# A change to a kernel

A Trainium2 kernel in Tile. Each change is traced through the code before it is run; then its result is given, and at the end why.

## The inputs

The reference program's inputs, by name, type and shape:

~~~text
x: float32 [16, 128, 256]
ctx_512: float32 [16, 128, 128]
itok_BxS2xS_0_7: int32 [16, 128, 128]
L0_attn_Wq: float32 [256, 256]
L0_attn_bq: float32 [256]
L0_attn_Wk: float32 [256, 256]
L0_attn_bk: float32 [256]
L0_attn_Wv: float32 [256, 256]
L0_attn_bv: float32 [256]
L0_attn_Wo: float32 [256, 256]
L0_attn_bo: float32 [256]
L0_xattn_proj_in: float32 [8, 512, 256]
L0_xattn_proj_out: float32 [8, 256, 512]
L0_ffn_weight: float32 [256, 256]
~~~

## The kernel

This version passes the check below.

~~~python
from contextlib import ExitStack
import concourse.bass as bass
import concourse.tile as tile
from concourse import mybir
from concourse.bass import ts
from concourse.masks import make_identity
from concourse._compat import with_exitstack
F32 = mybir.dt.float32
BF16 = mybir.dt.bfloat16
I32 = mybir.dt.int32
AF = mybir.ActivationFunctionType
ALU = mybir.AluOpType
AX = mybir.AxisListType
P = 128
MASKED = -1e30
TAKEN = -3e38
MAGIC = 12582912.0
def view(ap, offset, dims):
    return bass.AP(ap.tensor, ap.offset + offset, [ap.ap[0], *dims])
@with_exitstack
def decoder_kernel(ctx: ExitStack, tc: tile.TileContext, i: dict, out: bass.AP):
    nc = tc.nc
    NB, S, D = 16, 128, 256
    NH, DH, TOPK = 16, 16, 32
    E, DFF = 8, 512
    TB = 2
    T = TB * S
    NT = NB // TB
    DC = D // P
    FC = DFF // P
    HC = NH // DC
    NQ = S // 16
    SCALE = 1.0 / (DH ** 0.5)
    const = ctx.enter_context(tc.tile_pool(name="const", bufs=1))
    wts = ctx.enter_context(tc.tile_pool(name="wts", bufs=1))
    b1 = ctx.enter_context(tc.tile_pool(name="b1", bufs=1))
    b2 = ctx.enter_context(tc.tile_pool(name="b2", bufs=2))
    b3 = ctx.enter_context(tc.tile_pool(name="b3", bufs=3))
    PS = bass.MemoryType.PSUM
    ps = ctx.enter_context(tc.tile_pool(name="ps", bufs=4, space=PS))
    psh = ctx.enter_context(tc.tile_pool(name="psh", bufs=2, space=PS))
    pso = ctx.enter_context(tc.tile_pool(name="pso", bufs=2, space=PS))
    def psum(name, dtype=F32):
        return ps.tile([P, 512], dtype, tag="ps", name=name)
    tc.keep_in_program_order(nc.scalar.preload_act_table_set("natural_log_exp_and_others"))
    def load(t):
        xT = b2.tile([P, DC, T], F32, tag="xT", name=f"xT{t}")
        nc.sync.dma_start(xT, i["xT"][:, ts(t, T)].rearrange("(c p) s -> p c s", p=P))
        x = b2.tile([P, TB, D], F32, tag="x", name=f"x{t}")
        nc.sync.dma_start(x, i["x"][ts(t, T), :].rearrange("(b p) d -> p b d", p=P))
        return xT, x
    def load_gates(t):
        w = b2.tile([P, TB, S], F32, tag="ctx", name=f"ctx{t}")
        nc.sync.dma_start(w, i["ctx_512"][ts(t, TB)].rearrange("b k s -> k b s"))
        n = b2.tile([P, TB, S], I32, tag="tok", name=f"tok{t}")
        nc.sync.dma_start(n, i["itok"][ts(t, TB)].rearrange("b k s -> k b s"))
        return w, n
    def weight(name):
        w = wts.tile([P, DC, D], F32, tag=name, name=name)
        nc.sync.dma_start(w, i[name].rearrange("(c p) o -> p c o", p=P))
        return w
    wqT, wkT = weight("WqT"), weight("WkT")
    loaded = load(0)
    wvT = weight("WvT")
    bq = const.tile([P, DC], F32, name="bq")
    bk = const.tile([P, DC], F32, name="bk")
    nc.scalar.dma_start(bq, i["bq"])
    nc.scalar.dma_start(bk, i["bk"])
    bv = const.tile([P, D], F32, name="bv")
    bo = const.tile([P, D], F32, name="bo")
    nc.scalar.dma_start(bv, i["bv"].partition_broadcast(P))
    nc.scalar.dma_start(bo, i["bo"].partition_broadcast(P))
    woT = weight("WoT")
    gates = load_gates(0)
    hada = wts.tile([P, P], F32, name="hada")
    nc.sync.dma_start(hada, i["hada"][0:P, 0:P])
    wf = weight("Wf")
    w_in = wts.tile([P, E, DC, DFF], F32, name="w_in")
    w_out = wts.tile([P, E, FC, D], F32, name="w_out")
    for e in range(E):
        nc.sync.dma_start(w_in[:, e], i["w_in"][e].rearrange("(c p) d -> p c d", p=P))
        nc.sync.dma_start(w_out[:, e], i["w_out"][e].rearrange("(c p) d -> p c d", p=P))
    ident = const.tile([P, P], F32, name="ident")
    make_identity(nc, ident)
    ident16 = const.tile([P, P], BF16, name="ident16")
    nc.vector.tensor_copy(ident16, ident)
    cm8 = const.tile([P, HC, 16], F32, name="cm8")
    nc.gpsimd.memset(cm8, 0.0)
    nc.gpsimd.affine_select(
        out=cm8, in_=cm8, compare_op=ALU.is_ge, fill=MASKED, base=0, pattern=[[-16, HC], [-1, 16]], channel_multiplier=1
    )
    nc.gpsimd.affine_select(
        out=cm8, in_=cm8, compare_op=ALU.is_ge, fill=0.0, base=0, pattern=[[-16, HC], [0, 16]], channel_multiplier=1
    )
    cmask = const.tile([P, 16], F32, name="cmask")
    nc.vector.tensor_reduce(cmask, cm8.rearrange("p h k -> p k h"), AX.X, ALU.add)
    def zeroed(shape, n, name):
        got = []
        for k in range(n):
            z = const.tile(shape, F32, name=f"{name}{k}")
            nc.any.memset(z, 0.0)
            got.append(z)
        return got
    qblks = zeroed([P, TB, NQ, HC, 16], 2, "qblk")
    vms = zeroed([P, NH, 64], 2 * TB, "vm")
    wks = zeroed([P, 768], 3, "wk")
    exs = zeroed([P, 768], 2, "ex")
    pTs = zeroed([P, HC, S], 2, "pT")
    def room(n):
        return 64 * n if n < 4 else 256 + 128 * (n - 4)
    def keys(n):
        return slice(room(n), room(n) + 16 * (n + 1))
    def layernorm(dst, src, name):
        mv = b2.tile([P, TB, 2], F32, tag="mv", name=f"mv_{name}")
        for b in range(TB):
            st = b2.tile([P, 6], F32, tag="st", name=f"st_{name}_{b}")
            nc.vector.bn_stats(st, src[:, b])
            nc.vector.bn_aggr(mv[:, b], st)
        var = b2.tile([P, TB], F32, tag="var", name=f"var_{name}")
        nc.gpsimd.tensor_scalar(var, mv[:, :, 1], 1e-5, None, ALU.add)
        rstd = b2.tile([P, TB], F32, tag="rstd", name=f"rstd_{name}")
        nc.scalar.activation(rstd, var, AF.Ln)
        nc.scalar.activation(rstd, rstd, AF.Exp, scale=-0.5)
        nc.gpsimd.tensor_tensor(var, var, rstd, ALU.mult)
        nc.gpsimd.tensor_tensor(var, var, rstd, ALU.mult)
        nc.gpsimd.tensor_scalar(var, var, -0.5, 1.5, ALU.mult, ALU.add)
        nc.gpsimd.tensor_tensor(rstd, rstd, var, ALU.mult)
        for b in range(TB):
            nc.vector.tensor_scalar(
                dst[:, b], src[:, b], mv[:, b, 0:1], rstd[:, b : b + 1], ALU.subtract, ALU.mult
            )
    def queries_keys(t, c, xT):
        pp = psum(f"pqk{t}_{c}").rearrange("p (w s) -> p w s", w=2)
        for j, w in enumerate((wqT, wkT)):
            for cc in range(DC):
                nc.tensor.matmul(
                    pp[:, j], w[:, cc, ts(c, P)], xT[:, cc], start=cc == 0, stop=cc == DC - 1
                )
        qT = b2.tile([P, TB, S], F32, tag="qT", name=f"qT{t}_{c}")
        nc.scalar.activation(
            qT, pp[:, 0].rearrange("p (b s) -> p b s", b=TB), AF.Identity, bias=bq[:, c : c + 1]
        )
        kT = b3.tile([P, TB, S], F32, tag="kT", name=f"kT{t}_{c}")
        nc.scalar.activation(
            kT, pp[:, 1].rearrange("p (b s) -> p b s", b=TB), AF.Identity, bias=bk[:, c : c + 1]
        )
        qblk = qblks[(t * DC + c) % len(qblks)]
        for h in range(HC):
            nc.sync.dma_start(
                qblk[ts(h, DH), :, :, h].rearrange("p b m q -> p (b m) q"),
                qT[ts(h, DH)].rearrange("p b (m q) -> p (b m) q", q=16),
            )
        return qblk, kT
    def values(t, xT, x):
        for b in range(TB):
            pv = psum(f"pv{t}_{b}")
            for c in range(DC):
                nc.tensor.matmul(pv[:, :D], xT[:, c, ts(b, S)], wvT[:, c], start=c == 0, stop=c == DC - 1)
            vm = vms[(t * TB + b) % len(vms)]
            nc.vector.tensor_tensor(
                view(vm, 0, [[256, 4], [80, 4], [1, DH]]),
                pv[:, :D].rearrange("p (g h d) -> p g h d", g=4, h=4),
                bv.rearrange("p (g h d) -> p g h d", g=4, h=4),
                ALU.add,
            )
            nc.gpsimd.tensor_tensor(x[:, b], x[:, b], bo, ALU.add)
    def attn_scores(n, qblk, kT, b):
        hi, lo = psum(f"psh{n}"), psum(f"psl{n}")
        for m in range(NQ):
            dst = hi[:, ts(m - 4, 128)] if m >= 4 else lo[:, ts(m, 64)]
            nc.tensor.matmul(
                dst, qblk[:, b, m].rearrange("p h q -> p (h q)"), kT[:, b, : 128 if m >= 4 else 64], start=True, stop=True
            )
        sc = b3.tile([P, 768], F32, tag="sc", name=f"sc{n}")
        nc.scalar.copy(sc[:, 256:768], hi)
        nc.scalar.copy(sc[:, 0:256], lo[:, :256])
        for start, step in ((0, 80), (320, 144)):
            d = view(sc, start, [[step, 4], [1, 16]])
            nc.gpsimd.tensor_tensor(d, d, cmask.unsqueeze(1).to_broadcast([P, 4, 16]), ALU.add)
        return sc
    def attn_weights(n, sc):
        wk, ex = wks[n % len(wks)], exs[n % len(exs)]
        m8 = b2.tile([P, NQ, TOPK], F32, tag="m8", name=f"m8{n}")
        nb = b2.tile([P, NQ], F32, tag="nb", name=f"nb{n}")
        z = b2.tile([P, NQ], F32, tag="z", name=f"z{n}")
        for r in range(TOPK // 8):
            left = wk if r else sc
            for m in range(0 if r == 0 else 2, NQ):
                nc.vector.max(m8[:, m, ts(r, 8)], left[:, keys(m)])
            if r == 0:
                nc.vector.tensor_scalar(nb, m8[:, :, 0], -SCALE, None, ALU.mult)
                for m in range(NQ):
                    nc.scalar.activation(
                        ex[:, keys(m)], sc[:, keys(m)], AF.Exp, bias=nb[:, m : m + 1], scale=SCALE,
                        accum_out=z[:, m : m + 1] if m < 2 else None,
                    )
            for m in range(2, NQ):
                nc.vector.match_replace(wk[:, keys(m)], m8[:, m, ts(r, 8)], left[:, keys(m)], TAKEN)
        d8 = b2.tile([P, NQ - 2, TOPK], F32, tag="d8", name=f"d8{n}")
        nc.gpsimd.tensor_tensor(
            d8, m8[:, 2:], m8[:, 2:, 0:1].to_broadcast([P, NQ - 2, TOPK]), ALU.subtract
        )
        nc.scalar.activation(d8, d8, AF.Exp, scale=SCALE)
        nc.vector.tensor_reduce(z[:, 2:], d8, AX.X, ALU.add)
        rz = b2.tile([P, NQ], F32, tag="rz", name=f"rz{n}")
        nc.vector.reciprocal(rz, z)
        for m in range(2, NQ):
            nc.vector.tensor_scalar(
                wk[:, keys(m)], wk[:, keys(m)], TAKEN, rz[:, m : m + 1], ALU.is_equal, ALU.mult
            )
        nc.gpsimd.tensor_tensor(
            wk[:, 0:128].rearrange("p (m k) -> p m k", m=2),
            ex[:, 0:128].rearrange("p (m k) -> p m k", m=2),
            rz[:, 0:2].unsqueeze(2).to_broadcast([P, 2, 64]),
            ALU.mult,
        )
        nc.gpsimd.tensor_tensor(wk[:, 128:768], wk[:, 128:768], ex[:, 128:768], ALU.mult)
        return wk
    def attn_apply(n, p, vm, oT, c, b):
        hi, lo = psum(f"pth{n}"), psum(f"ptl{n}")
        for m in range(4):
            nc.tensor.transpose(lo[0:64, ts(m, P)], p[:, room(m) : room(m) + 64], ident)
        for m in range(4, NQ):
            nc.tensor.transpose(hi[:, ts(m - 4, P)], p[:, room(m) : room(m) + 128], ident)
        pT = pTs[n % len(pTs)]
        nc.scalar.copy(
            view(pT[0:64], 0, [[16, 4], [S, HC], [1, 16]]),
            lo[0:64].rearrange("p (m h q) -> p m h q", m=4, h=HC),
        )
        nc.scalar.copy(
            view(pT, 64, [[16, 4], [S, HC], [1, 16]]), hi.rearrange("p (m h q) -> p m h q", m=4, h=HC)
        )
        av = psum(f"pav{n}")
        for k in range(4):
            for g in range(2):
                h = 4 * g + k
                nc.tensor.matmul(
                    av[ts(g, 64), :S], vm[:, c * HC + h], pT[:, h], start=k == 0, stop=k == 3
                )
        nc.scalar.copy(oT[:, c, ts(b, S)], av[:, :S])
    def attn_end(t, oT, x, at):
        r = b1.tile([P, TB, D], F32, tag="r", name=f"r1_{t}")
        py = psum(f"py{t}").rearrange("p (b d) -> p b d", b=TB)
        for b in range(TB):
            for c in range(DC):
                nc.tensor.matmul(py[:, b], oT[:, c, ts(b, S)], woT[:, c], start=c == 0, stop=c == DC - 1)
        nc.vector.tensor_tensor(r, py, x, ALU.add)
        x1 = b2.tile([P, TB, D], F32, tag="x1", name=f"x1_{t}")
        layernorm(x1, r, f"a{t}")
        x1T = b2.tile([P, DC, T], F32, tag="x1T", name=f"x1T{t}")
        pt = psum(f"px1{t}")
        for b in range(TB):
            for c in range(DC):
                nc.tensor.transpose(pt[:, ts(c * TB + b, P)], x1[:, b, ts(c, P)], ident)
        nc.scalar.copy(x1T.rearrange("p c s -> p (c s)"), pt)
        at.update(x1=x1, x1T=x1T)
    def token_gates(t, w, tok):
        tf = b1.tile([P, TB, S], F32, tag="tf", name=f"tf{t}")
        nc.gpsimd.tensor_copy(tf, tok)
        pg = psum(f"pg{t}")
        for b in range(TB):
            nc.tensor.transpose(pg[:, ts(b, S)], w[:, b], ident)
            nc.tensor.transpose(pg[:, ts(TB + b, S)], tf[:, b], ident)
        wt = b1.tile([P, 2, TB, S], F32, tag="wt", name=f"wt{t}")
        nc.scalar.copy(wt.rearrange("p a b s -> p (a b s)"), pg)
        gate = b2.tile([P, TB, E], F32, tag="gate", name=f"gate{t}")
        for b in range(TB):
            for e in range(E):
                junk = b2.tile([P, S], F32, tag="junk", name=f"junk{t}_{b}_{e}")
                nc.vector.scalar_tensor_tensor(
                    junk, wt[:, 1, b], float(e), wt[:, 0, b], ALU.is_equal, ALU.mult,
                    accum_out=gate[:, b, e : e + 1],
                )
        return gate
    def experts(t, x1, x1T, gate, at):
        acc = b2.tile([P, TB, D], F32, tag="acc", name=f"acc{t}")
        def down(e, hT):
            po = pso.tile([P, TB, D], F32, tag="po", name=f"po{t}_{e}")
            for b in range(TB):
                for f in range(FC):
                    nc.tensor.matmul(
                        po[:, b], hT[:, f, ts(b, S)], w_out[:, e, f], start=f == 0, stop=f == FC - 1
                    )
                nc.vector.scalar_tensor_tensor(
                    acc[:, b], po[:, b], gate[:, b, e : e + 1], (acc if e else x1)[:, b], ALU.mult, ALU.add
                )
        waiting = None
        for e in range(E):
            hT = b2.tile([P, FC, T], F32, tag="hT", name=f"hT{t}_{e}")
            for k in range(FC // 2):
                ph = psh.tile([P, 2, T], F32, tag="ph", name=f"ph{t}_{e}_{k}")
                for f in range(2):
                    for c in range(DC):
                        nc.tensor.matmul(
                            ph[:, f], w_in[:, e, c, ts(2 * k + f, P)], x1T[:, c], start=c == 0, stop=c == DC - 1
                        )
                nc.scalar.activation(hT[:, ts(k, 2)], ph, AF.Relu)
            if waiting:
                down(*waiting)
            waiting = (e, hT)
            yield HEAVY
        down(*waiting)
        at.update(acc=acc)
    wfT = wts.tile([P, DC, D], BF16, name="wfT")
    wfs = wts.tile([P, D], F32, name="wfs")
    def ternary():
        for c in range(DC):
            s = b2.tile([P, 1], F32, tag="ws", name=f"ws{c}")
            nc.vector.tensor_reduce(s, wf[:, c], AX.X, ALU.add, apply_absolute_value=True)
            nc.vector.tensor_scalar(s, s, 1.0 / D, 1e-5, ALU.mult, ALU.max)
            rs = b2.tile([P, 1], F32, tag="wrs", name=f"wrs{c}")
            nc.vector.reciprocal(rs, s)
            up = b1.tile([P, D], F32, tag="t1", name=f"wup{c}")
            nc.vector.tensor_scalar(up, wf[:, c], rs, 0.5, ALU.mult, ALU.is_gt)
            lo = b1.tile([P, D], F32, tag="t2", name=f"wlo{c}")
            nc.vector.tensor_scalar(lo, wf[:, c], rs, -0.5, ALU.mult, ALU.is_lt)
            tern = b1.tile([P, D], BF16, tag="tern", name=f"tern{c}")
            nc.vector.tensor_tensor(tern, up, lo, ALU.subtract)
            pt = psum(f"pwf{c}", BF16)
            for k in range(DC):
                nc.tensor.transpose(pt[:, ts(k, P)], tern[:, ts(k, P)], ident16)
            nc.scalar.copy(wfT[:, :, ts(c, P)], pt[:, :D].rearrange("p (c s) -> p c s", c=DC))
            pw = psum(f"pws{c}")
            nc.tensor.matmul(pw[:, :P], s.to_broadcast([P, P]), ident, start=True, stop=True)
            nc.scalar.copy(wfs[:, ts(c, P)], pw[:, :P])
    def ffn(t, acc):
        x2 = b1.tile([P, TB, D], F32, tag="x2", name=f"x2_{t}")
        layernorm(x2, acc, f"e{t}")
        sd = b1.tile([P, TB, DC, P], F32, tag="t1", name=f"sd{t}")
        for c, op in enumerate((ALU.add, ALU.subtract)):
            nc.gpsimd.tensor_tensor(sd[:, :, c], x2[:, :, 0:P], x2[:, :, P:D], op)
        yield LIGHT
        pt = psum(f"psd{t}")
        for b in range(TB):
            for c in range(DC):
                nc.tensor.transpose(pt[:, ts(b * DC + c, P)], sd[:, b, c], ident)
        sdT = b1.tile([P, TB, DC, P], F32, tag="t2", name=f"sdT{t}")
        nc.scalar.copy(sdT.rearrange("p b c s -> p (b c s)"), pt)
        px = psum(f"pxh{t}")
        for b in range(TB):
            for c in range(DC):
                nc.tensor.matmul(px[:, ts(b * DC + c, P)], sdT[:, b, c], hada, start=True, stop=True)
        xh = b1.tile([P, TB, D], F32, tag="xh", name=f"xh{t}")
        nc.scalar.copy(xh.rearrange("p b d -> p (b d)"), px)
        yield LIGHT
        s = b2.tile([P, TB], F32, tag="qs", name=f"qs{t}")
        nc.vector.tensor_reduce(s, xh, AX.X, ALU.max, apply_absolute_value=True)
        nc.vector.tensor_scalar(s, s, 1e-5, 1.0 / 7.0, ALU.max, ALU.mult)
        rs = b2.tile([P, TB], F32, tag="qrs", name=f"qrs{t}")
        nc.vector.reciprocal(rs, s)
        q = b1.tile([P, TB, D], F32, tag="t1", name=f"q{t}")
        for b in range(TB):
            nc.vector.tensor_scalar(q[:, b], xh[:, b], rs[:, b : b + 1], MAGIC, ALU.mult, ALU.add)
        nc.vector.tensor_scalar(q, q, MAGIC, 7.0, ALU.subtract, ALU.min)
        qi = b1.tile([P, TB, D], BF16, tag="qi", name=f"qi{t}")
        nc.vector.tensor_scalar(qi, q, -8.0, None, ALU.max)
        yield LIGHT
        pq = psum(f"pq{t}", BF16)
        for b in range(TB):
            for c in range(DC):
                nc.tensor.transpose(pq[:, ts(b * DC + c, P)], qi[:, b, ts(c, P)], ident16)
        qT = b1.tile([P, TB, DC, P], BF16, tag="qiT", name=f"qiT{t}")
        nc.scalar.copy(qT.rearrange("p b c s -> p (b c s)"), pq)
        pf = psum(f"pf{t}").rearrange("p (b d) -> p b d", b=TB)
        y = b1.tile([P, TB, D], F32, tag="t2", name=f"y{t}")
        for b in range(TB):
            for c in range(DC):
                nc.tensor.matmul(pf[:, b], qT[:, b, c], wfT[:, c], start=c == 0, stop=c == DC - 1)
            nc.vector.scalar_tensor_tensor(y[:, b], pf[:, b], s[:, b : b + 1], wfs, ALU.mult, ALU.mult)
        nc.gpsimd.tensor_tensor(x2, y, x2, ALU.add)
        yield LIGHT
        layernorm(y, x2, f"f{t}")
        nc.sync.dma_start(out[ts(t, T), :].rearrange("(b p) d -> p b d", p=P), y)
        yield LIGHT
    LIGHT, HEAVY = 1, 6
    STEPS = 5 * LIGHT + E * HEAVY
    def rest(t, at, gate_inputs):
        gate = token_gates(t, *gate_inputs)
        yield from experts(t, at["x1"], at["x1T"], gate, at)
        yield from ffn(t, at["acc"])
    PER_T = DC * TB
    UNITS = NT * PER_T
    LAG = 2
    inputs, qk, outs, scores = {0: loaded}, {}, {}, {}
    gate_inputs = {0: gates}
    def project(k):
        t, c = divmod(k, DC)
        if t == NT:
            return
        qk[k] = queries_keys(t, c, inputs[t][0])
        if c == 0:
            values(t, *inputs[t])
        if c == DC - 1 and t + 1 < NT:
            inputs[t + 1] = load(t + 1)
            gate_inputs[t + 1] = load_gates(t + 1)
    def score(u):
        if u < UNITS:
            scores[u] = attn_scores(u, *qk[u // TB], u % TB)
    def apply(u, p):
        t, (c, b) = u // PER_T, divmod(u % PER_T, TB)
        attn_apply(u, p, vms[(t * TB + b) % len(vms)], outs[t], c, b)
        if u % PER_T == PER_T - 1:
            at = {}
            attn_end(t, outs[t], inputs[t][1], at)
            todo.append(rest(t, at, gate_inputs[t]))
    def steps():
        while todo:
            yield from todo.pop(0)
    todo = []
    work = steps()
    project(0)
    score(0)
    last = None
    done = 0
    for u in range(UNITS):
        t, n = divmod(u, PER_T)
        if n == 0:
            outs[t] = b2.tile([P, DC, T], F32, tag="oT", name=f"oT{t}")
        if u % TB == 0:
            project(u // TB + 1)
        score(u + 1)
        p = attn_weights(u, scores.pop(u))
        if last:
            apply(*last)
        last = (u, p)
        if u == PER_T - 1:
            ternary()
        while done * PER_T < STEPS * (u + 1 - PER_T - LAG):
            done += next(work)
    apply(*last)
    for _ in work:
        pass
def kernel(**inputs):
    import numpy as np
    import concourse.bacc as bacc
    from concourse.bass_utils import run_bass_kernel_spmd
    a = {k: np.asarray(v) for k, v in inputs.items()}
    D, P_ = 256, 128
    x = a["x"].reshape(-1, D)
    h = np.array([[1.0]])
    while h.shape[0] < D:
        h = np.block([[h, h], [h, -h]])
    laid = {
        "x": x,
        "xT": x.T,
        "ctx_512": a["ctx_512"],
        "itok": a["itok_BxS2xS_0_7"],
        "WqT": a["L0_attn_Wq"].T,
        "WkT": a["L0_attn_Wk"].T,
        "WvT": a["L0_attn_Wv"].T,
        "WoT": a["L0_attn_Wo"].T,
        "bq": a["L0_attn_bq"].reshape(2, P_).T,
        "bk": a["L0_attn_bk"].reshape(2, P_).T,
        "bv": a["L0_attn_bv"],
        "bo": a["L0_attn_bo"],
        "w_in": a["L0_xattn_proj_in"].transpose(0, 2, 1),
        "w_out": a["L0_xattn_proj_out"].transpose(0, 2, 1),
        "Wf": a["L0_ffn_weight"],
        "hada": (h / np.sqrt(D)).astype(np.float32),
    }
    nc = bacc.Bacc("TRN2", target_bir_lowering=False, num_devices=1)
    arrays, args = {}, {}
    for name, v in laid.items():
        v = np.ascontiguousarray(v)
        arrays[f"in_{name}"] = v
        args[name] = nc.dram_tensor(f"in_{name}", v.shape, mybir.dt.from_np(v.dtype), kind="ExternalInput").ap()
    out = nc.dram_tensor("out_y", x.shape, F32, kind="ExternalOutput").ap()
    with tile.TileContext(nc) as tc:
        decoder_kernel(tc, args, out)
    r = run_bass_kernel_spmd(nc, [arrays], core_ids=[0])
    return r.results[0]["out_y"].reshape(a["x"].shape)
~~~

## The check

Each version is built for the chip and then run in the instruction-level simulator with its race detector on. The run must end, and the outputs must be finite and agree with the reference within bounds. A version can fail by a data race, a semaphore race, a deadlock, NaN or inf, wrong values, a read of memory that it has not written, or a refusal by the build. The simulator fills memory that was never written with NaN and refuses most reads of bytes that still belong to an earlier tile. Tile gives a tile its slot at its first write; tiles of one tag take their slots in the order in which the code first writes them, while other ready work may be reordered; a deadlock over slots is found when the kernel is built.

## Change 1, to the kernel above

~~~diff
--- before.py
+++ after.py
@@ -23,9 +23,11 @@
     NB, S, D = 16, 128, 256
     NH, DH, TOPK = 16, 16, 32
     E, DFF = 8, 512
-    TB = 2
+    SIZES = (1, 1, 2, 2, 2, 2, 2, 2, 2)
+    FIRST = [sum(SIZES[:t]) for t in range(len(SIZES))]
+    NT = len(SIZES)
+    TB = max(SIZES)
     T = TB * S
-    NT = NB // TB
     DC = D // P
     FC = DFF // P
     HC = NH // DC
@@ -43,47 +45,59 @@
     def psum(name, dtype=F32):
         return ps.tile([P, 512], dtype, tag="ps", name=name)
     tc.keep_in_program_order(nc.scalar.preload_act_table_set("natural_log_exp_and_others"))
-    def load(t):
+    def load(t, q):
+        n, toks = SIZES[t], slice(FIRST[t] * S, (FIRST[t] + SIZES[t]) * S)
         xT = b2.tile([P, DC, T], F32, tag="xT", name=f"xT{t}")
-        nc.sync.dma_start(xT, i["xT"][:, ts(t, T)].rearrange("(c p) s -> p c s", p=P))
+        q.dma_start(xT[:, :, : n * S], i["xT"][:, toks].rearrange("(c p) s -> p c s", p=P))
         x = b2.tile([P, TB, D], F32, tag="x", name=f"x{t}")
-        nc.sync.dma_start(x, i["x"][ts(t, T), :].rearrange("(b p) d -> p b d", p=P))
+        nc.sync.dma_start(x[:, :n], i["x"][toks, :].rearrange("(b p) d -> p b d", p=P))
         return xT, x
     def load_gates(t):
+        n, bs = SIZES[t], slice(FIRST[t], FIRST[t] + SIZES[t])
         w = b2.tile([P, TB, S], F32, tag="ctx", name=f"ctx{t}")
-        nc.sync.dma_start(w, i["ctx_512"][ts(t, TB)].rearrange("b k s -> k b s"))
-        n = b2.tile([P, TB, S], I32, tag="tok", name=f"tok{t}")
-        nc.sync.dma_start(n, i["itok"][ts(t, TB)].rearrange("b k s -> k b s"))
-        return w, n
-    def weight(name):
+        nc.sync.dma_start(w[:, :n], i["ctx_512"][bs].rearrange("b k s -> k b s"))
+        k = b2.tile([P, TB, S], I32, tag="tok", name=f"tok{t}")
+        nc.sync.dma_start(k[:, :n], i["itok"][bs].rearrange("b k s -> k b s"))
+        return w, k
+    def weight(name, loads):
         w = wts.tile([P, DC, D], F32, tag=name, name=name)
-        nc.sync.dma_start(w, i[name].rearrange("(c p) o -> p c o", p=P))
+        src = i[name].rearrange("(c p) o -> p c o", p=P)
+        for q, cols in loads:
+            q.dma_start(w[:, :, cols], src[:, :, cols])
         return w
-    wqT, wkT = weight("WqT"), weight("WkT")
-    loaded = load(0)
-    wvT = weight("WvT")
     bq = const.tile([P, DC], F32, name="bq")
     bk = const.tile([P, DC], F32, name="bk")
+    wqT = weight("WqT", [(nc.sync, ts(0, P))])
+    wkT = weight("WkT", [(nc.scalar, ts(0, P))])
     nc.scalar.dma_start(bq, i["bq"])
     nc.scalar.dma_start(bk, i["bk"])
+    loaded = load(0, nc.sync)
+    for w, name in ((wqT, "WqT"), (wkT, "WkT")):
+        nc.sync.dma_start(w[:, :, ts(1, P)], i[name].rearrange("(c p) o -> p c o", p=P)[:, :, ts(1, P)])
+    wvT = weight("WvT", [(nc.sync, slice(0, D))])
     bv = const.tile([P, D], F32, name="bv")
     bo = const.tile([P, D], F32, name="bo")
     nc.scalar.dma_start(bv, i["bv"].partition_broadcast(P))
     nc.scalar.dma_start(bo, i["bo"].partition_broadcast(P))
-    woT = weight("WoT")
-    gates = load_gates(0)
+    next_loaded = load(1, nc.sync)
+    woT = weight("WoT", [(nc.sync, slice(0, D))])
+    gates0 = load_gates(0)
     hada = wts.tile([P, P], F32, name="hada")
-    nc.sync.dma_start(hada, i["hada"][0:P, 0:P])
-    wf = weight("Wf")
+    wf = wts.tile([P, DC, D], F32, tag="Wf", name="Wf")
     w_in = wts.tile([P, E, DC, DFF], F32, name="w_in")
     w_out = wts.tile([P, E, FC, D], F32, name="w_out")
-    for e in range(E):
-        nc.sync.dma_start(w_in[:, e], i["w_in"][e].rearrange("(c p) d -> p c d", p=P))
-        nc.sync.dma_start(w_out[:, e], i["w_out"][e].rearrange("(c p) d -> p c d", p=P))
-    ident = const.tile([P, P], F32, name="ident")
-    make_identity(nc, ident)
-    ident16 = const.tile([P, P], BF16, name="ident16")
-    nc.vector.tensor_copy(ident16, ident)
+    def load_experts(es):
+        for e in es:
+            nc.sync.dma_start(w_in[:, e], i["w_in"][e].rearrange("(c p) d -> p c d", p=P))
+            nc.sync.dma_start(w_out[:, e], i["w_out"][e].rearrange("(c p) d -> p c d", p=P))
+    load_experts(range(0, 3))
+    hmask = const.tile([P, HC], F32, name="hmask")
+    nc.gpsimd.memset(hmask, 1.0)
+    for base, step in ((0, 1), (DH - 1, -1)):
+        nc.gpsimd.affine_select(
+            out=hmask, in_=hmask, compare_op=ALU.is_ge, fill=0.0, base=base, pattern=[[-DH * step, HC]],
+            channel_multiplier=step,
+        )
     cm8 = const.tile([P, HC, 16], F32, name="cm8")
     nc.gpsimd.memset(cm8, 0.0)
     nc.gpsimd.affine_select(
@@ -94,71 +108,89 @@
     )
     cmask = const.tile([P, 16], F32, name="cmask")
     nc.vector.tensor_reduce(cmask, cm8.rearrange("p h k -> p k h"), AX.X, ALU.add)
-    def zeroed(shape, n, name):
-        got = []
-        for k in range(n):
-            z = const.tile(shape, F32, name=f"{name}{k}")
-            nc.any.memset(z, 0.0)
-            got.append(z)
-        return got
-    qblks = zeroed([P, TB, NQ, HC, 16], 2, "qblk")
-    vms = zeroed([P, NH, 64], 2 * TB, "vm")
-    wks = zeroed([P, 768], 3, "wk")
-    exs = zeroed([P, 768], 2, "ex")
-    pTs = zeroed([P, HC, S], 2, "pT")
+    ident = const.tile([P, P], F32, name="ident")
+    make_identity(nc, ident)
+    ident16 = const.tile([P, P], BF16, name="ident16")
+    nc.gpsimd.tensor_copy(ident16, ident)
+    def buffers(shape, n, name):
+        return [const.tile(shape, F32, name=f"{name}{k}") for k in range(n)]
+    wks = buffers([P, 768], 3, "wk")
+    exs = buffers([P, 768], 2, "ex")
+    pTs = buffers([P, HC, S], 2, "pT")
+    vms = buffers([P, NH, 64], 4, "vm")
+    qblks = buffers([P, TB, NQ, HC, 16], 2, "qblk")
+    for eng, z in (
+        (nc.vector, wks[0]), (nc.scalar, exs[0]), (nc.gpsimd, vms[0]), (nc.gpsimd, wks[1]), (nc.gpsimd, exs[1]),
+        (nc.gpsimd, pTs[0]), (nc.gpsimd, vms[1]), (nc.gpsimd, pTs[1]), (nc.gpsimd, wks[2]),
+        (nc.gpsimd, qblks[0][:, 1]), (nc.gpsimd, qblks[1][:, 1]), (nc.gpsimd, vms[2]), (nc.gpsimd, vms[3]),
+    ):
+        if eng is nc.scalar:
+            eng.activation(z, wqT[:, 0, 0:1].to_broadcast(z.shape), AF.Copy, scale=0.0)
+        else:
+            eng.memset(z, 0.0)
     def room(n):
         return 64 * n if n < 4 else 256 + 128 * (n - 4)
     def keys(n):
         return slice(room(n), room(n) + 16 * (n + 1))
     def layernorm(dst, src, name):
+        n = src.shape[1]
         mv = b2.tile([P, TB, 2], F32, tag="mv", name=f"mv_{name}")
-        for b in range(TB):
+        for b in range(n):
             st = b2.tile([P, 6], F32, tag="st", name=f"st_{name}_{b}")
             nc.vector.bn_stats(st, src[:, b])
             nc.vector.bn_aggr(mv[:, b], st)
-        var = b2.tile([P, TB], F32, tag="var", name=f"var_{name}")
-        nc.gpsimd.tensor_scalar(var, mv[:, :, 1], 1e-5, None, ALU.add)
-        rstd = b2.tile([P, TB], F32, tag="rstd", name=f"rstd_{name}")
+        var = b2.tile([P, TB], F32, tag="var", name=f"var_{name}")[:, :n]
+        nc.gpsimd.tensor_scalar(var, mv[:, :n, 1], 1e-5, None, ALU.add)
+        rstd = b2.tile([P, TB], F32, tag="rstd", name=f"rstd_{name}")[:, :n]
         nc.scalar.activation(rstd, var, AF.Ln)
         nc.scalar.activation(rstd, rstd, AF.Exp, scale=-0.5)
         nc.gpsimd.tensor_tensor(var, var, rstd, ALU.mult)
         nc.gpsimd.tensor_tensor(var, var, rstd, ALU.mult)
         nc.gpsimd.tensor_scalar(var, var, -0.5, 1.5, ALU.mult, ALU.add)
         nc.gpsimd.tensor_tensor(rstd, rstd, var, ALU.mult)
-        for b in range(TB):
+        for b in range(n):
             nc.vector.tensor_scalar(
                 dst[:, b], src[:, b], mv[:, b, 0:1], rstd[:, b : b + 1], ALU.subtract, ALU.mult
             )
     def queries_keys(t, c, xT):
+        n = SIZES[t]
         pp = psum(f"pqk{t}_{c}").rearrange("p (w s) -> p w s", w=2)
         for j, w in enumerate((wqT, wkT)):
             for cc in range(DC):
                 nc.tensor.matmul(
-                    pp[:, j], w[:, cc, ts(c, P)], xT[:, cc], start=cc == 0, stop=cc == DC - 1
+                    pp[:, j, : n * S], w[:, cc, ts(c, P)], xT[:, cc, : n * S], start=cc == 0, stop=cc == DC - 1
                 )
-        qT = b2.tile([P, TB, S], F32, tag="qT", name=f"qT{t}_{c}")
+        kT = b3.tile([P, TB, S], F32, tag="kT", name=f"kT{t}_{c}")
+        qblk = qblks[(t * DC + c) % len(qblks)]
+        ins = None
+        if t == 0:
+            for h in range(HC):
+                nc.vector.tensor_scalar(
+                    qblk[:, 0, :, h], pp[:, 0, :S].rearrange("p (m q) -> p m q", q=16), bq[:, c : c + 1],
+                    hmask[:, h : h + 1], ALU.add, ALU.mult,
+                )
+        else:
+            qT = b2.tile([P, TB, S], F32, tag="qT", name=f"qT{t}_{c}")
+            nc.scalar.activation(
+                qT[:, :n], pp[:, 0, : n * S].rearrange("p (b s) -> p b s", b=n), AF.Identity, bias=bq[:, c : c + 1]
+            )
         nc.scalar.activation(
-            qT, pp[:, 0].rearrange("p (b s) -> p b s", b=TB), AF.Identity, bias=bq[:, c : c + 1]
+            kT[:, :n], pp[:, 1, : n * S].rearrange("p (b s) -> p b s", b=n), AF.Identity, bias=bk[:, c : c + 1]
         )
-        kT = b3.tile([P, TB, S], F32, tag="kT", name=f"kT{t}_{c}")
-        nc.scalar.activation(
-            kT, pp[:, 1].rearrange("p (b s) -> p b s", b=TB), AF.Identity, bias=bk[:, c : c + 1]
-        )
-        qblk = qblks[(t * DC + c) % len(qblks)]
-        for h in range(HC):
-            nc.sync.dma_start(
-                qblk[ts(h, DH), :, :, h].rearrange("p b m q -> p (b m) q"),
-                qT[ts(h, DH)].rearrange("p b (m q) -> p (b m) q", q=16),
-            )
-        return qblk, kT
+        if t:
+            for h in range(HC):
+                ins = nc.sync.dma_start(
+                    qblk[ts(h, DH), :n, :, h].rearrange("p b m q -> p (b m) q"),
+                    qT[ts(h, DH), :n].rearrange("p b (m q) -> p (b m) q", q=16),
+                )
+        return qblk, kT, ins
     def values(t, xT, x):
-        for b in range(TB):
+        for b in range(SIZES[t]):
             pv = psum(f"pv{t}_{b}")
             for c in range(DC):
                 nc.tensor.matmul(pv[:, :D], xT[:, c, ts(b, S)], wvT[:, c], start=c == 0, stop=c == DC - 1)
-            vm = vms[(t * TB + b) % len(vms)]
             nc.vector.tensor_tensor(
-                view(vm, 0, [[256, 4], [80, 4], [1, DH]]),
+                view(vms[(FIRST[t] + b) % len(vms)], 0, [[256, 4], [80, 4], [1, DH]]),
                 pv[:, :D].rearrange("p (g h d) -> p g h d", g=4, h=4),
                 bv.rearrange("p (g h d) -> p g h d", g=4, h=4),
                 ALU.add,
@@ -196,6 +228,7 @@
                     )
             for m in range(2, NQ):
                 nc.vector.match_replace(wk[:, keys(m)], m8[:, m, ts(r, 8)], left[:, keys(m)], TAKEN)
+            yield
         d8 = b2.tile([P, NQ - 2, TOPK], F32, tag="d8", name=f"d8{n}")
         nc.gpsimd.tensor_tensor(
             d8, m8[:, 2:], m8[:, 2:, 0:1].to_broadcast([P, NQ - 2, TOPK]), ALU.subtract
@@ -215,8 +248,9 @@
             ALU.mult,
         )
         nc.gpsimd.tensor_tensor(wk[:, 128:768], wk[:, 128:768], ex[:, 128:768], ALU.mult)
-        return wk
-    def attn_apply(n, p, vm, oT, c, b):
+        yield
+    def attn_apply(n, vm, oT, c, b):
+        p = wks[n % len(wks)]
         hi, lo = psum(f"pth{n}"), psum(f"ptl{n}")
         for m in range(4):
             nc.tensor.transpose(lo[0:64, ts(m, P)], p[:, room(m) : room(m) + 64], ident)
@@ -238,52 +272,62 @@
                     av[ts(g, 64), :S], vm[:, c * HC + h], pT[:, h], start=k == 0, stop=k == 3
                 )
         nc.scalar.copy(oT[:, c, ts(b, S)], av[:, :S])
-    def attn_end(t, oT, x, at):
+    def attn_end(t, oT, x):
+        n = SIZES[t]
         r = b1.tile([P, TB, D], F32, tag="r", name=f"r1_{t}")
         py = psum(f"py{t}").rearrange("p (b d) -> p b d", b=TB)
-        for b in range(TB):
+        for b in range(n):
             for c in range(DC):
                 nc.tensor.matmul(py[:, b], oT[:, c, ts(b, S)], woT[:, c], start=c == 0, stop=c == DC - 1)
-        nc.vector.tensor_tensor(r, py, x, ALU.add)
+        nc.vector.tensor_tensor(r[:, :n], py[:, :n], x[:, :n], ALU.add)
         x1 = b2.tile([P, TB, D], F32, tag="x1", name=f"x1_{t}")
-        layernorm(x1, r, f"a{t}")
+        layernorm(x1[:, :n], r[:, :n], f"a{t}")
+        return x1
+    def transposed(t, x1):
+        n = SIZES[t]
         x1T = b2.tile([P, DC, T], F32, tag="x1T", name=f"x1T{t}")
-        pt = psum(f"px1{t}")
-        for b in range(TB):
-            for c in range(DC):
-                nc.tensor.transpose(pt[:, ts(c * TB + b, P)], x1[:, b, ts(c, P)], ident)
-        nc.scalar.copy(x1T.rearrange("p c s -> p (c s)"), pt)
-        at.update(x1=x1, x1T=x1T)
-    def token_gates(t, w, tok):
+        pt = psum(f"px1{t}").rearrange("p (c s) -> p c s", c=DC)
+        for b in range(n):
+            for c in range(DC):
+                nc.tensor.transpose(pt[:, c, ts(b, S)], x1[:, b, ts(c, P)], ident)
+        nc.scalar.copy(x1T[:, :, : n * S], pt[:, :, : n * S])
+        return x1T
+    gates = {}
+    def token_gates(t):
+        n, (w, tok) = SIZES[t], gate_inputs.pop(t)
         tf = b1.tile([P, TB, S], F32, tag="tf", name=f"tf{t}")
-        nc.gpsimd.tensor_copy(tf, tok)
-        pg = psum(f"pg{t}")
-        for b in range(TB):
-            nc.tensor.transpose(pg[:, ts(b, S)], w[:, b], ident)
-            nc.tensor.transpose(pg[:, ts(TB + b, S)], tf[:, b], ident)
+        nc.gpsimd.tensor_copy(tf[:, :n], tok[:, :n])
+        pg = psum(f"pg{t}").rearrange("p (a b s) -> p a b s", a=2, b=TB)
+        for b in range(n):
+            nc.tensor.transpose(pg[:, 0, b], w[:, b], ident)
+            nc.tensor.transpose(pg[:, 1, b], tf[:, b], ident)
         wt = b1.tile([P, 2, TB, S], F32, tag="wt", name=f"wt{t}")
-        nc.scalar.copy(wt.rearrange("p a b s -> p (a b s)"), pg)
-        gate = b2.tile([P, TB, E], F32, tag="gate", name=f"gate{t}")
-        for b in range(TB):
-            for e in range(E):
+        nc.scalar.copy(wt[:, :, :n], pg[:, :, :n])
+        gates[t] = gate = b2.tile([P, TB, E], F32, tag="gate", name=f"gate{t}")
+        yield
+        for e in range(E):
+            for b in range(n):
                 junk = b2.tile([P, S], F32, tag="junk", name=f"junk{t}_{b}_{e}")
                 nc.vector.scalar_tensor_tensor(
                     junk, wt[:, 1, b], float(e), wt[:, 0, b], ALU.is_equal, ALU.mult,
                     accum_out=gate[:, b, e : e + 1],
                 )
-        return gate
-    def experts(t, x1, x1T, gate, at):
-        acc = b2.tile([P, TB, D], F32, tag="acc", name=f"acc{t}")
+            if e % 2:
+                yield
+    def experts(t, x1, x1T, acc):
+        n = SIZES[t]
+        up_cost, down_cost = 0.2 + 0.8 * n, 1.8
         def down(e, hT):
             po = pso.tile([P, TB, D], F32, tag="po", name=f"po{t}_{e}")
-            for b in range(TB):
+            for b in range(n):
                 for f in range(FC):
                     nc.tensor.matmul(
                         po[:, b], hT[:, f, ts(b, S)], w_out[:, e, f], start=f == 0, stop=f == FC - 1
                     )
                 nc.vector.scalar_tensor_tensor(
-                    acc[:, b], po[:, b], gate[:, b, e : e + 1], (acc if e else x1)[:, b], ALU.mult, ALU.add
+                    acc[:, b], po[:, b], gates[t][:, b, e : e + 1], (acc if e else x1)[:, b], ALU.mult, ALU.add
                 )
+                yield down_cost
         waiting = None
         for e in range(E):
             hT = b2.tile([P, FC, T], F32, tag="hT", name=f"hT{t}_{e}")
@@ -292,18 +336,23 @@
                 for f in range(2):
                     for c in range(DC):
                         nc.tensor.matmul(
-                            ph[:, f], w_in[:, e, c, ts(2 * k + f, P)], x1T[:, c], start=c == 0, stop=c == DC - 1
+                            ph[:, f, : n * S], w_in[:, e, c, ts(2 * k + f, P)], x1T[:, c, : n * S],
+                            start=c == 0, stop=c == DC - 1,
                         )
-                nc.scalar.activation(hT[:, ts(k, 2)], ph, AF.Relu)
+                nc.scalar.activation(hT[:, ts(k, 2), : n * S], ph[:, :, : n * S], AF.Relu)
+                yield up_cost
             if waiting:
-                down(*waiting)
+                yield from down(*waiting)
             waiting = (e, hT)
-            yield HEAVY
-        down(*waiting)
-        at.update(acc=acc)
+            yield None
+        yield from down(*waiting)
+    def cost(n):
+        return E * (2 * (0.2 + 0.8 * n) + 1.8 * n)
     wfT = wts.tile([P, DC, D], BF16, name="wfT")
     wfs = wts.tile([P, D], F32, name="wfs")
     def ternary():
+        nc.sync.dma_start(hada, i["hada"][0:P, 0:P])
+        nc.sync.dma_start(wf, i["Wf"].rearrange("(c p) o -> p c o", p=P))
         for c in range(DC):
             s = b2.tile([P, 1], F32, tag="ws", name=f"ws{c}")
             nc.vector.tensor_reduce(s, wf[:, c], AX.X, ALU.add, apply_absolute_value=True)
@@ -323,111 +372,161 @@
             pw = psum(f"pws{c}")
             nc.tensor.matmul(pw[:, :P], s.to_broadcast([P, P]), ident, start=True, stop=True)
             nc.scalar.copy(wfs[:, ts(c, P)], pw[:, :P])
-    def ffn(t, acc):
-        x2 = b1.tile([P, TB, D], F32, tag="x2", name=f"x2_{t}")
-        layernorm(x2, acc, f"e{t}")
-        sd = b1.tile([P, TB, DC, P], F32, tag="t1", name=f"sd{t}")
+    def ffn(t, b0, n, acc, last):
+        tag = f"{t}_{b0}"
+        eng = nc.vector if last else nc.gpsimd
+        def tmp(name, dtype=F32):
+            return b1.tile([P, TB, D], dtype, tag=name, name=f"{name}_{tag}")[:, b0 : b0 + n]
+        x2 = tmp("x2")
+        layernorm(x2, acc[:, b0 : b0 + n], f"e{tag}")
+        sd = tmp("t1")
         for c, op in enumerate((ALU.add, ALU.subtract)):
-            nc.gpsimd.tensor_tensor(sd[:, :, c], x2[:, :, 0:P], x2[:, :, P:D], op)
-        yield LIGHT
-        pt = psum(f"psd{t}")
-        for b in range(TB):
-            for c in range(DC):
-                nc.tensor.transpose(pt[:, ts(b * DC + c, P)], sd[:, b, c], ident)
-        sdT = b1.tile([P, TB, DC, P], F32, tag="t2", name=f"sdT{t}")
-        nc.scalar.copy(sdT.rearrange("p b c s -> p (b c s)"), pt)
-        px = psum(f"pxh{t}")
-        for b in range(TB):
-            for c in range(DC):
-                nc.tensor.matmul(px[:, ts(b * DC + c, P)], sdT[:, b, c], hada, start=True, stop=True)
-        xh = b1.tile([P, TB, D], F32, tag="xh", name=f"xh{t}")
-        nc.scalar.copy(xh.rearrange("p b d -> p (b d)"), px)
-        yield LIGHT
-        s = b2.tile([P, TB], F32, tag="qs", name=f"qs{t}")
+            eng.tensor_tensor(sd[:, :, ts(c, P)], x2[:, :, 0:P], x2[:, :, P:D], op)
+        yield
+        pt = psum(f"psd{tag}").rearrange("p (b d) -> p b d", b=TB)
+        for b in range(n):
+            for c in range(DC):
+                nc.tensor.transpose(pt[:, b, ts(c, P)], sd[:, b, ts(c, P)], ident)
+        sdT = tmp("t2")
+        nc.scalar.copy(sdT, pt[:, :n])
+        yield
+        px = psum(f"pxh{tag}").rearrange("p (b d) -> p b d", b=TB)
+        for b in range(n):
+            for c in range(DC):
+                nc.tensor.matmul(px[:, b, ts(c, P)], sdT[:, b, ts(c, P)], hada, start=True, stop=True)
+        xh = tmp("xh")
+        nc.scalar.copy(xh, px[:, :n])
+        yield
+        s = b2.tile([P, TB], F32, tag="qs", name=f"qs{tag}")[:, :n]
         nc.vector.tensor_reduce(s, xh, AX.X, ALU.max, apply_absolute_value=True)
         nc.vector.tensor_scalar(s, s, 1e-5, 1.0 / 7.0, ALU.max, ALU.mult)
-        rs = b2.tile([P, TB], F32, tag="qrs", name=f"qrs{t}")
+        rs = b2.tile([P, TB], F32, tag="qrs", name=f"qrs{tag}")[:, :n]
         nc.vector.reciprocal(rs, s)
-        q = b1.tile([P, TB, D], F32, tag="t1", name=f"q{t}")
-        for b in range(TB):
+        q = tmp("t1")
+        for b in range(n):
             nc.vector.tensor_scalar(q[:, b], xh[:, b], rs[:, b : b + 1], MAGIC, ALU.mult, ALU.add)
         nc.vector.tensor_scalar(q, q, MAGIC, 7.0, ALU.subtract, ALU.min)
-        qi = b1.tile([P, TB, D], BF16, tag="qi", name=f"qi{t}")
+        qi = tmp("qi", BF16)
         nc.vector.tensor_scalar(qi, q, -8.0, None, ALU.max)
-        yield LIGHT
-        pq = psum(f"pq{t}", BF16)
-        for b in range(TB):
-            for c in range(DC):
-                nc.tensor.transpose(pq[:, ts(b * DC + c, P)], qi[:, b, ts(c, P)], ident16)
-        qT = b1.tile([P, TB, DC, P], BF16, tag="qiT", name=f"qiT{t}")
-        nc.scalar.copy(qT.rearrange("p b c s -> p (b c s)"), pq)
-        pf = psum(f"pf{t}").rearrange("p (b d) -> p b d", b=TB)
-        y = b1.tile([P, TB, D], F32, tag="t2", name=f"y{t}")
-        for b in range(TB):
-            for c in range(DC):
-                nc.tensor.matmul(pf[:, b], qT[:, b, c], wfT[:, c], start=c == 0, stop=c == DC - 1)
+        yield
+        pq = psum(f"pq{tag}", BF16).rearrange("p (b d) -> p b d", b=TB)
+        for b in range(n):
+            for c in range(DC):
+                nc.tensor.transpose(pq[:, b, ts(c, P)], qi[:, b, ts(c, P)], ident16)
+        qT = tmp("qiT", BF16)
+        nc.scalar.copy(qT, pq[:, :n])
+        yield
+        pf = psum(f"pf{tag}").rearrange("p (b d) -> p b d", b=TB)
+        y = tmp("t2")
+        for b in range(n):
+            for c in range(DC):
+                nc.tensor.matmul(pf[:, b], qT[:, b, ts(c, P)], wfT[:, c], start=c == 0, stop=c == DC - 1)
             nc.vector.scalar_tensor_tensor(y[:, b], pf[:, b], s[:, b : b + 1], wfs, ALU.mult, ALU.mult)
-        nc.gpsimd.tensor_tensor(x2, y, x2, ALU.add)
-        yield LIGHT
-        layernorm(y, x2, f"f{t}")
-        nc.sync.dma_start(out[ts(t, T), :].rearrange("(b p) d -> p b d", p=P), y)
-        yield LIGHT
-    LIGHT, HEAVY = 1, 6
-    STEPS = 5 * LIGHT + E * HEAVY
-    def rest(t, at, gate_inputs):
-        gate = token_gates(t, *gate_inputs)
-        yield from experts(t, at["x1"], at["x1T"], gate, at)
-        yield from ffn(t, at["acc"])
-    PER_T = DC * TB
-    UNITS = NT * PER_T
-    LAG = 2
-    inputs, qk, outs, scores = {0: loaded}, {}, {}, {}
-    gate_inputs = {0: gates}
-    def project(k):
-        t, c = divmod(k, DC)
-        if t == NT:
+        eng.tensor_tensor(x2, y, x2, ALU.add)
+        layernorm(y, x2, f"f{tag}")
+        toks = slice((FIRST[t] + b0) * S, (FIRST[t] + b0 + n) * S)
+        nc.sync.dma_start(out[toks, :].rearrange("(b p) d -> p b d", p=P), y)
+        yield
+    units = [(t, c, b) for t in range(NT) for c in range(DC) for b in range(SIZES[t])]
+    inputs, qk, outs, scores = {0: loaded, 1: next_loaded}, {}, {}, {}
+    gate_inputs = {0: gates0}
+    small, todo = [], []
+    projected = []
+    def project(u):
+        if u >= len(units) or units[u][:2] in projected:
             return
-        qk[k] = queries_keys(t, c, inputs[t][0])
+        t, c, _ = units[u]
+        projected.append((t, c))
+        *qk[t, c], ins = queries_keys(t, c, inputs[t][0])
         if c == 0:
             values(t, *inputs[t])
-        if c == DC - 1 and t + 1 < NT:
-            inputs[t + 1] = load(t + 1)
+        if (t, c) == (1, 1):
+            with tc.issue_after(ins.ins):
+                load_experts(range(3, E))
+        if c == DC - 1 and 0 < t < NT - 1:
+            inputs[t + 1] = load(t + 1, nc.sync)
+        if c == DC - 1 and t < NT - 1:
             gate_inputs[t + 1] = load_gates(t + 1)
     def score(u):
-        if u < UNITS:
-            scores[u] = attn_scores(u, *qk[u // TB], u % TB)
-    def apply(u, p):
-        t, (c, b) = u // PER_T, divmod(u % PER_T, TB)
-        attn_apply(u, p, vms[(t * TB + b) % len(vms)], outs[t], c, b)
-        if u % PER_T == PER_T - 1:
-            at = {}
-            attn_end(t, outs[t], inputs[t][1], at)
-            todo.append(rest(t, at, gate_inputs[t]))
-    def steps():
-        while todo:
-            yield from todo.pop(0)
-    todo = []
-    work = steps()
-    project(0)
-    score(0)
-    last = None
-    done = 0
-    for u in range(UNITS):
-        t, n = divmod(u, PER_T)
-        if n == 0:
-            outs[t] = b2.tile([P, DC, T], F32, tag="oT", name=f"oT{t}")
-        if u % TB == 0:
-            project(u // TB + 1)
-        score(u + 1)
-        p = attn_weights(u, scores.pop(u))
-        if last:
-            apply(*last)
-        last = (u, p)
-        if u == PER_T - 1:
+        if u < len(units):
+            t, c, b = units[u]
+            scores[u] = attn_scores(u, *qk[t, c], b)
+    def attention():
+        project(0)
+        project(1)
+        score(0)
+        before = []
+        for u, (t, c, b) in enumerate(units):
+            if (c, b) == (0, 0):
+                outs[t] = b2.tile([P, DC, T], F32, tag="oT", name=f"oT{t}")
+            project(u + 2)
+            score(u + 1)
+            for _ in attn_weights(u, scores.pop(u)):
+                yield t
+                if before:
+                    before.pop(0)()
+            last = c == DC - 1 and b == SIZES[t] - 1
+            before = after(u, t, c, b, last)
+            if last:
+                small.append((t, token_gates(t)))
+        for step in before:
+            step()
+    def after(u, t, c, b, last):
+        at = {}
+        def products():
+            attn_apply(u, vms[(FIRST[t] + b) % len(vms)], outs[t], c, b)
+        def end():
+            at["x1"] = attn_end(t, outs[t], inputs[t][1])
+        def turn():
+            todo.append((t, at["x1"], transposed(t, at["x1"])))
+        return [products, end, turn] if last else [products]
+    def rest():
+        ready = None
+        for t in range(NT):
+            while not todo:
+                yield None
+            _, x1, x1T = todo.pop(0)
+            while small and small[0][0] <= t:
+                for _ in small.pop(0)[1]:
+                    pass
+            acc = b2.tile([P, TB, D], F32, tag="acc", name=f"acc{t}")
+            for c in experts(t, x1, x1T, acc):
+                if c is None:
+                    if ready:
+                        next(ready, None)
+                else:
+                    yield c
+            if t < NT - 1:
+                ready = ffn(t, 0, SIZES[t], acc, False)
+        ends = [ffn(t, b, 1, acc, True) for b in range(SIZES[t])]
+        while ends:
+            for f in list(ends):
+                if next(f, 0) == 0:
+                    ends.remove(f)
+        yield 0.0
+    def pace(k):
+        k -= steps_of[0]
+        got = 0.0
+        for t in range(1, NT):
+            part = min(max(k, 0), steps_of[t])
+            got += cost(SIZES[t - 1]) * part / steps_of[t]
+            k -= steps_of[t]
+        return got
+    work = rest()
+    done = 0.0
+    steps_of = [5 * DC * n for n in SIZES]
+    count = 0
+    for t in attention():
+        count += 1
+        if small and next(small[0][1], 0) == 0:
+            small.pop(0)
+        while done < pace(count - 4):
+            c = next(work)
+            if c is None:
+                break
+            done += c
+        if count == 15:
             ternary()
-        while done * PER_T < STEPS * (u + 1 - PER_T - LAG):
-            done += next(work)
-    apply(*last)
     for _ in work:
         pass
 def kernel(**inputs):
~~~

### Trace

1. Hunks in order.
 - `SIZES = (1, 1, 2, ...)`: nine groups, 16 rows in all; `TB` stays 2.
 - `load`, `load_gates`, `weight`: partial fills of tags `xT`, `x`, `ctx`, `tok`; weight columns split over the sync and scalar queues; `load(1)` early.
 - `hada` and `wf` loads move into `ternary`; experts 3..7 load inside `project` under `tc.issue_after`.
 - New `hmask`; explicit engine fills of `wks`, `exs`, `pTs`, `vms` and half of each `qblks`.
 - `layernorm`, `queries_keys`, `values`: sized by `n`; for t = 0 VectorE fills `qblk` from PSUM.
 - `attn_weights` becomes a generator of 5 yields; `attn_apply` takes `wks[n % 3]`.
 - `attn_end`, `transposed`, `token_gates`, `experts`: split and sized; gates are kept in a dict.
 - `ffn(t, b0, n, acc, last)`: `tmp` makes `b1` tiles with tags `x2`, `t1`, `t2`, `xh`, `qi`, `qiT`, and slices them.
 - The driver becomes `attention`, `after`, `rest`, `pace`; the last group runs one `ffn` per row, alternately.

2. `qblks` zeros. Is anything outside the diagonal unwritten? Only `qblks[0][:, 1]` and `qblks[1][:, 1]` are filled by memset. For t = 0, c = 0 and c = 1 use slots 0 and 1, and for every h the op writes `qblk[:, 0, :, h]` on all 128 partitions as (q + bq)·hmask. `hmask` keeps p - 16h ≥ 0 and 15 + 16h - p ≥ 0, so it is 1 only on head h. Together the two halves cover each buffer. Each op has one PSUM tensor input and two fp32 `[P, 1]` scalars; the Trainium skill's VectorE page requires two pointer scalars to share a dtype, and they do. Closed.

3. `qblks` reuse. The prologue projects (0,0) and (0,1) and scores unit 0. At u = 0, `project(2)` is (1,0) on slot 0, whose reader, unit 0, is already traced. At u = 1, (1,1) takes slot 1 after unit 1 was scored at u = 0. At u = 2, (2,0) takes slot 0 after unit 2 was scored at u = 1. At u = 4, (2,1) takes slot 1 after unit 3. `project(u + 2)` opens a group whose slot was last used two groups earlier, by a unit at most u - 1. Closed.

4. Fills. The scalar fill of `exs[0]` reads `wqT[:, 0, 0:1]`, which the first `WqT` DMA wrote, and multiplies a finite weight by 0.0. The list holds wks 0-2, exs 0-1, pTs 0-1 and vms 0-3, so every buffer gets its zeros. Closed.

5. Late loads. Experts 3..7 are traced at u = 1, in `project(3)`, where `ins` is the last `qblk` DMA of (1,1) and not None. `turn` for t = 0 follows the third yield of u = 2, count 13, so `experts(0)` is traced later. `ternary` runs at count 15. `ffn(0)` is advanced only inside `experts(1)`, which needs `todo` of t = 1, appended during u = 4, after count 20. `hada`, `wf`, `wfT` and `wfs` are written before that. Closed.

6. Slots of `x`. `load(2)` at u = 1 reuses the slot of `x0`, whose last reader `attn_end(0)` is traced during u = 2. Does that reader need anything behind `x2`? `py0` follows `pqk2_0`, `pv2_0`, `pv2_1` and the score tiles in tag `ps`. Those need `xT2`, whose slot `xT0` is free after the t = 0 projections, and `vms[2]` and `vms[3]`. None needs `x2`; only the gpsimd add of `bo` does, and it holds no PSUM. No cycle here. `ctx2` waits in the same way for `token_gates(0)`, started at count 11, and `pg0` needs nothing from `ctx2`.

7. Gates. `token_gates(0)` has 5 yields and ends on its sixth `next`. `rest` drains every entry with `small[0][0] <= t` before `experts`, so `gates[t]` and all 8 columns are traced before `down` reads them. The append to `small` precedes `turn`. Closed.

8. Pacing. cost(1) = 8·(2·1.0 + 1.8) = 30.4 and cost(2) = 57.6. At count 15, `pace(11)` gives 3.04 and `todo` is filled. An empty `todo` yields None and breaks. `experts` gives 8 None values and `ffn` needs 7 `next` calls (6 yields and the end), so `ready` for t finishes inside `experts(t + 1)`. Up to t = 7, only one `ffn` is live at a time, and its `b1` tiles rotate in sequence: `t1` holds sd, then q, and `t2` holds sdT, then y. Closed.

9. The tail. For t = 8, `SIZES[8]` is 2, so
 `ends = [ffn(t, b, 1, acc, True) for b in range(SIZES[t])]`
 holds two generators, and `for f in list(ends): if next(f, 0) == 0` steps them alternately. Do they share slots? `tmp` is
 `b1.tile([P, TB, D], dtype, tag=name, name=f"{name}_{tag}")[:, b0 : b0 + n]`.
 Each call makes a new tile; the slice picks disjoint columns but not a common tile. Pool `b1` has `bufs=1`, so tag `x2` has one slot for `x2_8_0` and `x2_8_1`.

10. First round by hand. Generator 0 writes `x2_8_0` through `layernorm`, then `sd` (tile `t1_8_0`, first), and yields. Generator 1 writes `x2_8_1`, which needs the slot of `x2_8_0`. That slot is released after all accessors of `x2_8_0`, the last being `eng.tensor_tensor(x2, y, x2, op)` with its `layernorm(y, x2, ...)` in generator 0's sixth step, traced much later. Late tracing alone was harmless in step 6, so the question is whether generator 0 can reach its sixth step without generator 1.

11. It cannot. Tag `t1` is first written in the order sd of row 0, sd of row 1, q of row 0, q of row 1, on one slot. Row 0's q must follow row 1's sd. Row 1's sd reads `x2_8_1`. `x2_8_1` waits for the release of `x2_8_0`, which needs row 0's y, its `pf` product, its `qiT`, its `qi` and finally row 0's q. The chain closes on itself: q0 → sd1 → x2_8_1 → release of x2_8_0 → y0 → q0.

12. A second cycle through PSUM: tag `ps` orders `psd8_0`, `psd8_1`, `pxh8_0`. `psd8_1` is first written by the transpose of row 1's sd, which is stuck behind `x2_8_1`; `pxh8_0` comes after it in tag order, and row 0 needs `pxh8_0` to finish. Tag `t2` does the same with sdT of row 0, sdT of row 1 and y of row 0. Reordering other ready work does not help, because each link is a tag order, a release or a data dependency.

13. Could the cycle be escaped by disjoint columns? Slots are allotted to whole tiles and `BassTileRelease` is per tile, so `[:, 0:1]` and `[:, 1:2]` do not coexist in one slot. It closes as a fault.

14. Weighing. Fills, late loads, gates and the slots of `x` and `ctx` hold. The interleaved final `ffn` pair on single-slot tags forms a certain cycle on every schedule, and it would be met when the schedule is built, before any value or race is observed. The forecast is a slot deadlock around `x2_8_1` and `t1`.

Verdict before the run: it deadlocks (chance of passing: 4 in 100).

### Result

The version deadlocked.

~~~text
DeadlockException: Deadlock detected!
Tile x2_8_1_7200 (needed by I-7214, InstTensorScalarPtr from kernel.py::152) is waiting for a slot of tag 'x2' of pool 'b1' (bufs=1); all of that tag's slots are held by x2_8_0_7182.
If the tiles on a line above must be live at the same time, raise bufs= for their tag or give some of them another tag.
  line 567, in kernel: with tile.TileContext(nc) as tc:
~~~

## Trying a fix

Steps 9 to 11 found it: I-7214, row 1's normalising write in `layernorm`, needs x2_8_1_7200, while x2_8_0_7182 holds the one slot of `x2`. Both rows must share each temporary, `t1`, `t2`, `xh`, `qi` and `qiT` included, so the alternation can stay.

~~~diff
--- before.py
+++ after.py
@@ -373,9 +373,15 @@
             nc.tensor.matmul(pw[:, :P], s.to_broadcast([P, P]), ident, start=True, stop=True)
             nc.scalar.copy(wfs[:, ts(c, P)], pw[:, :P])
+    made = {}
     def ffn(t, b0, n, acc, last):
+        calls = []
         tag = f"{t}_{b0}"
         eng = nc.vector if last else nc.gpsimd
         def tmp(name, dtype=F32):
-            return b1.tile([P, TB, D], dtype, tag=name, name=f"{name}_{tag}")[:, b0 : b0 + n]
+            calls.append(name)
+            key = (t, name, calls.count(name))
+            if key not in made:
+                made[key] = b1.tile([P, TB, D], dtype, tag=name, name=f"{name}_{t}_{len(calls)}")
+            return made[key][:, b0 : b0 + n]
         x2 = tmp("x2")
         layernorm(x2, acc[:, b0 : b0 + n], f"e{tag}")
~~~

Each row takes its own columns of one tile. The `t1` tile of sd is last read in round 2, before q in round 4; sdT is last read in round 3, before y in round 6. No release then waits on later work. PSUM tiles are emptied in their own round, and SBUF use does not grow, where row-specific tags would risk overflow. What remains is a race or a wrong value that the deadlock hid. Chance of passing: 80 in 100.

The patched version passed the check.

The run confirms that the rows can alternate on one tile per temporary. The patched version was not run on a chip. The patch cures the fault and keeps the alternation; it gives up a separate release per row. "Both rows must share each temporary" is too strong: once `x2` is shared, none of `t1`, `t2`, `xh`, `qi` and `qiT` closes a cycle, since each tile of these tags can be read for the last time before the next tile of its tag is written. No run tested sharing `x2` alone.

## Why change 1 failed

A tile takes its slot at its first write, tiles of one tag in code order, and the slot is freed only after the earlier tile's last access; the stated check gives the first two rules. Before the change one `ffn` generator handled both rows of a group in single tiles, and groups followed one another, so no tile of these tags waited on a later one.

On a chip. The build stops while the instructions are being ordered, so no program exists and nothing reaches a chip.

The trace in hindsight. The trace's forecast was right, by the real cause. Steps 9 to 11 decided it.

Step 3 is false at "by a unit at most u - 1": at u = 0, 1 and 2 the slot's last reader is unit u itself, already scored; the bound is u. Its closure stands.

Step 10 misquotes "`eng.tensor_tensor(x2, y, x2, op)`"; the line has `ALU.add`.

The cycles of step 12 through `ps` and `t2` pass through the same wait of `x2_8_1` for `x2_8_0`, so they are no second fault; the patched version leaves `ps` as it was and passes.

The slots of `x` and `ctx` weighed in step 6 are unchanged in the patched version, and its pass bears that step out.

To carry over. When one stage is split into generators stepped alternately, look at every tag that has fewer slots than the generators want tiles of it at once. Check whether the release of a held tile waits, through data or through the order of some tag, for the tile that needs its slot. A slice of a fresh tile does not share the slot.
